# A change to a kernel

A Trainium2 kernel in raw Bass. Each change is traced through the code before it is run; then its result is given, and at the end why.

## The inputs

The reference program's inputs, by name, type and shape:

~~~text
x: float32 [3125, 256]
src: int32 [50000]
dst: int32 [50000]
edge_attr_32: float32 [50000, 32]
L0_gnn_W_down: float32 [64, 256]
L0_gnn_b_down: float32 [64]
L0_gnn_W_time: float32 [64, 32]
L0_gnn_b_time: float32 [64]
L0_gnn_W_fusion: float32 [64, 128]
L0_gnn_b_fusion: float32 [64]
L0_gnn_W_up: float32 [256, 64]
L0_gnn_b_up: float32 [256]
L0_ffn_router_w: float32 [32, 256]
L0_ffn_router_b: float32 [32]
L0_ffn_W1: float32 [32, 256, 64]
L0_ffn_b1: float32 [32, 64]
L0_ffn_W2: float32 [32, 64, 256]
L0_ffn_b2: float32 [32, 256]
~~~

## The kernel

This version passes the check below. Parts that the changes do not touch are left out, as marked.

~~~python
from contextlib import ExitStack
import numpy as np
import concourse.bass as bass
from concourse import mybir
P = 128
NODES, CH, EDGES, ED = 3125, 256, 50000, 32
AD = 64
EXPERTS = 32
NB = -(-NODES // P)
CHUNKS, PAIRS, BATCH = 7, 4, 7
CT = PAIRS * 2 * BATCH
ET = CHUNKS * CT
GRP, GRPS = 4, 5
PIECE = GRPS * GRP
ST = PAIRS * PIECE
assert ET * P >= EDGES and ST >= CT + NB - 1 and ST <= P
ROW = AD + 2
PER_BANK, SLOT = 7, 72
BANK = 512
XT = NB + EXPERTS - 1
PRE = 5
NG = NB // PRE
PRE_HALVES = range(0, 2), range(2, PRE)
assert NB % PRE == 0
UP = AD + EXPERTS + 1
RING = 8
TROW = CH + 2
NO_NODE = NB * P - 1
assert NO_NODE >= NODES
EPS = 1e-5
f32, bf16, i32, u32 = mybir.dt.float32, mybir.dt.bfloat16, mybir.dt.int32, mybir.dt.uint32
ALU, ACT = mybir.AluOpType, mybir.ActivationFunctionType
AXX = mybir.AxisListType.X
ds = bass.ds
class Count:
    def __init__(self, eng, sem):
        self.eng, self.sem, self.n = eng, sem, 0
    def after(self, ins):
        ins.then_inc(self.sem, 1)
        self.n = self.n + 1
        self.eng.wait_ge(self.sem, self.n)
    def loop(self, i, start, stop, steps, body):
        n0 = self.n
        self.n = n0 + (i - start) * steps
        base = self.n
        body(i)
        self.n = n0 + (stop - start) * steps
def program(nc, x, src, attr_3, attr_1, wd_t, bd, wt_t, bt, wf_t, bf, wu_t, bu, wu_b, rw_t, rb, w1, b1, w2, b2, out):
    ctx = ExitStack()
    with ctx:
        def sb(name, shape, dt=f32):
            return ctx.enter_context(nc.sbuf_tensor(name, shape, dt))
        def sem(name):
            return ctx.enter_context(nc.semaphore(name))
        edges_sorted = nc.dram_tensor("edges_sorted", (CHUNKS * P * ST, ROW), f32, kind="Internal").ap()
        tokens = nc.dram_tensor("tokens", (NB * P, TROW), f32, kind="Internal").ap()
        table = sb("table", [1, CHUNKS + 1, P], i32)
        ident = sb("ident", [P, P])
        ones = sb("ones", [P, P])
        before = sb("before", [P, P])
# ... lines 61 to 80 left out
        pos_h = sb("pos_h", [P, CT], i32)
        pos_l = sb("pos_l", [P, CT], i32)
        cend = sb("cend", [P, EXPERTS + 1])
        cnt = sb("cnt", [P, EXPERTS])
        nt_i = sb("nt_i", [P, EXPERTS], i32)
        nt = sb("nt", [P, EXPERTS])
        tend = sb("tend", [P, EXPERTS])
        base = sb("base", [P, EXPERTS])
        le = sb("le", [P, EXPERTS])
        off = sb("off", [P, 1])
        attr_sb = sb("attr_sb", [3 * ED + 1, 2, 3 * P])
        ring = sb("ring", [P, 2, BATCH * ROW])
        idx_ring = sb("idx_ring", [P, 2, BATCH], u32)
        edges_sb = sb("edges_sb", [P, 2, PIECE * ROW])
        node_oh = sb("node_oh", [P, GRPS, GRP * P])
        bt_sb = sb("bt_sb", [1, AD])
        wd_sb = sb("wd_sb", [P, 2, AD + EXPERTS])
        bd_sb = sb("bd_sb", [AD, 1])
        wt_sb = sb("wt_sb", [3 * ED + 1, 3 * AD])
        wf_sb = sb("wf_sb", [P, AD])
        bf_sb = sb("bf_sb", [AD, 1])
        wu_sb = sb("wu_sb", [UP, CH + 2 * EXPERTS])
        wub_sb = sb("wub_sb", [P, 2, UP])
        rw_sb = sb("rw_sb", [P, 2, EXPERTS])
        rwc = wd_sb[:, :, AD:AD + EXPERTS]
        rb_sb = sb("rb_sb", [P, EXPERTS])
        b1_sb = sb("b1_sb", [P, EXPERTS * AD])
        w1_sb = sb("w1_sb", [P, EXPERTS * 2 * AD])
        w2_sb = sb("w2_sb", [AD + 1, EXPERTS * CH])
        token = sb("token", [P, NB, TROW])
        xs = token[:, :, 0:CH]
        nrm = sb("nrm", [P, PRE, CH])
        tmean = sb("tmean", [P, NB * AD])
        combT = sb("combT", [P, NB * P])
        mean5 = sb("mean5", [P, PRE, 2 * AD])
        stats = sb("stats", [P, PRE, 6])
        mv5 = sb("mv5", [P, PRE, 2])
        mv = sb("mv", [P, NB, 2])
        rstd = sb("rstd", [P, NB])
        gain = sb("gain", [P, NB])
        rcount = sb("rcount", [P, NB])
        xT = sb("xT", [P, 3, 2 * P])
        lgT_all = sb("lgT_all", [P, NB * P])
        lgT = lgT_all[0:AD + EXPERTS, :]
        fT = sb("fT", [UP, PRE * P])
        hT = sb("hT", [AD + 1, 2 * P])
        parts = sb("parts", [P, NB, 2 * EXPERTS])
        logits_sb = parts[:, :, EXPERTS:2 * EXPERTS]
        top = sb("top", [P, NB])
        from_last = sb("from_last", [P, EXPERTS])
        hid = sb("hid", [P, 2, AD])
        tok_in = sb("tok_in", [P, RING, TROW])
        place_oh = combT[:, 0:NB * P // 2].bitcast(bf16)
        tok_res = combT[:, 0:RING * CH].rearrange("p (r c) -> p r c", r=RING)
        lefts = lgT_all[:, 0:NB * XT].bitcast(bf16).rearrange("p (b k t) -> p b k t", b=NB, k=2)
        perm = sb("perm", [P, XT], u32)
        perm_f = sb("perm_f", [P, XT])
        sums = ctx.enter_context(nc.psum_tensor("sums", [P, 4 * BANK], f32))
        tfp = ctx.enter_context(nc.psum_tensor("tfp", [P, 2 * BANK], f32))
        trp = ctx.enter_context(nc.psum_tensor("trp", [P, BANK], f32))
        mmp = ctx.enter_context(nc.psum_tensor("mmp", [P, BANK], f32))
        banks = [sums[:, k * BANK:(k + 1) * BANK] for k in range(4)]
        tf_p = [tfp[:, h * BANK:(h + 1) * BANK] for h in range(2)]
        HALF = PRE * P // 2
        fused_p = [mmp[0:AD, 0:HALF], trp[0:AD, 0:HALF]]
        up_p = [banks[r % 4][:, 0:CH + 2 * EXPERTS] for r in range(PRE)]
        rw_sum, wur_p = banks[2][:, 0:EXPERTS], banks[3][0:UP, 0:EXPERTS]
        perm_p = trp[:, 0:2 * XT]
        nf_p = banks[0][0:AD + EXPERTS, 0:P]
        tok_p = [b[:, 0:2 * P] for b in tf_p]
        hid_p = [b[:, 0:AD] for b in (mmp, trp)]
        hT_p = [b[0:AD, 0:P] for b in banks[2:4]]
# ... lines 153 to 155 left out
        consts = sem("consts")
        ones_set = sem("ones_set")
        src_in, x_in, gw_in, mw_in, late_in = sem("src_in"), sem("x_in"), sem("gw_in"), sem("mw_in"), sem("late_in")
        cleared = sem("cleared")
# ... lines 160 to 171 left out
        tr_done, tr_copied, nf_done, nf_ready = sem("tr_done"), sem("tr_copied"), sem("nf_done"), sem("nf_ready")
        mean_ready, mt_done, mt_copied, fu_done, fu_ready, up_done, x1_ready = (
            sem("mean_ready"), sem("mt_done"), sem("mt_copied"), sem("fu_done"), sem("fu_ready"), sem("up_done"), sem("x1_ready"))
        tok_built, tok_normed, tok_out = sem("tok_built"), sem("tok_normed"), sem("tok_out")
        rw_summed, rwc_ready, wur_done, wur_ready = sem("rw_summed"), sem("rwc_ready"), sem("wur_done"), sem("wur_ready")
# ... lines 177 to 183 left out
        started = {f: 1 for f in (*ring_ready, tr_copied, nf_ready, tr_done, fu_ready, x1_ready, up_done,
                                  mt_done, lg_kept, lg_ready)}
        started |= {f: 2 for f in oh_used}
        def settled(eng):
            eng.sem_inc(passed[eng.engine], 1)
        passed = {eng.engine: sem(f"passed_{name}") for name, eng in
                  (("dve", nc.vector), ("pool", nc.gpsimd), ("pe", nc.tensor))}
        def expert_steps(eng, step, group=None, after=3):
            def steps(t, n=RING):
                for r in range(n):
                    if r % 4 == 0:
                        values = (group(t + r),) if group else ()
                    step(t + r, r, *values)
            steps(0)
            steps(RING)
            with eng.Fori(2, XT // RING) as m:
                steps(m * RING)
            steps(XT, after)
        LATE = 4 + 4 * 3
        block = ctx.enter_context(nc.Block())
        @block.sync
        def _(sp):
            sp.dma_start(src_i[:, :], src.rearrange("(p t) -> p t", p=P)).then_inc(src_in, 16)
            def clear(c, i):
                dst = edges_sorted[:, :].rearrange("(c p j) f -> c p (j f)", c=CHUNKS, p=P)
                sp.dma_start(dst[ds(c, 1), :, i * PIECE * ROW:(i + 1) * PIECE * ROW].rearrange("o p n -> (o p) n"),
                             empty_row[:, :]).then_inc(cleared, 16)
            def attributes(q, first=False):
                for h in range(2):
                    if not first:
                        sp.wait_ge(tf_done[h], q)
                    sp.dma_start(attr_sb[0:3 * ED, h, 0:2 * P], attr_3[:, ds((2 * q + h) * 2 * P, 2 * P)]).then_inc(attr_in[h], 16)
                    sp.dma_start(attr_sb[0:ED, h, 2 * P:3 * P], attr_1[:, ds((2 * q + h) * P, P)]).then_inc(attr_in[h], 16)
            def load_piece(c, i):
                if i == 0:
                    for h in range(2):
                        sp.wait_ge(scattered[h], BATCH * 16 * PAIRS * (c + 1))
                sp.wait_ge(oh_used[-1], 1 + PAIRS * c + i)
                sp.dma_start(edges_sb[:, i % 2, :], edges_sorted[:, :].rearrange("(c p j) f -> c p (j f)", c=CHUNKS, p=P)
                             [ds(c, 1), :, i * PIECE * ROW:(i + 1) * PIECE * ROW].rearrange("o p n -> (o p) n")
                             ).then_inc(edges_in[i % 2], 16)
# ... lines 225 to 254 left out
            def stage(s, ahead=None, first=False, last=False):
                for i in range(PAIRS):
                    if i == PAIRS - 1 and not last or i < PAIRS - 1 and not first:
                        attributes(PAIRS * s + i + 1)
                    if ahead:
                        ahead(s, i)
                    if i == 0:
                        load_piece(s - 1, 0)
                        load_piece(s - 1, 1)
                    elif i < PAIRS - 1:
                        load_piece(s - 1, i + 1)
            def clear_next(s, i):
                if i == 0:
                    sp.wait_ge(cleared, 16 * PAIRS * (s + 2))
                clear(s + 2, i)
            def share(s, i):
                clear_next(s, i)
                if i == 0:
                    n = EXPERTS // 4 * 2 * AD
                    sp.dma_start(w1_sb[:, ds((s - 1) * n, n)], w1[:, ds((s - 1) * n, n)]).then_inc(late_in, 16)
                elif i == 1:
                    n = EXPERTS // 4 * CH
                    sp.dma_start(w2_sb[0:AD, ds((s - 1) * n, n)], w2[:, ds((s - 1) * n, n)]).then_inc(late_in, 16)
                    sp.dma_start(w2_sb[AD:AD + 1, ds((s - 1) * n, n)], b2[:, ds((s - 1) * n, n)]).then_inc(late_in, 16)
            stage(1, share, first=True)
            with sp.Fori(2, CHUNKS - 2) as s:
                stage(s, share)
            stage(CHUNKS - 2)
            stage(CHUNKS - 1, last=True)
            for i in range(PAIRS):
                load_piece(CHUNKS - 1, i)
            with sp.Fori(0, NG) as g:
                sp.wait_ge(tok_built, 2 * (g + 1))
                sp.wait_ge(x1_ready, 1 + PRE * (g + 1))
# ... lines 289 to 291 left out
        def _(pool):
# ... lines 293 to 299 left out
            pool.iota(part_i[:, :], pattern=[[1, 1]], base=0, channel_multiplier=1).then_inc(consts, 1)
            pool.memset(ident[:, :], 0.0).then_inc(pool_step, 1)
            pool.memset(before[:, :], 0.0).then_inc(pool_step, 1)
            pool.wait_ge(pool_step, 4)
            pool.affine_select(out=before[:, :], in_=before[:, :], compare_op=ALU.is_ge, fill=1.0,
                               base=0, pattern=[[-1, P]], channel_multiplier=1).then_inc(consts, 1)
            pool.affine_select(out=ident[:, :], in_=ident[:, :], compare_op=ALU.not_equal, fill=1.0,
                               base=0, pattern=[[-1, P]], channel_multiplier=1).then_inc(consts, 1)
            with pool.Fori(0, CHUNKS) as s:
                pool.wait_ge(cleared, 16 * PAIRS * (s + 1))
                settled(pool)
                with pool.Fori(0, PAIRS) as i:
                    for h in range(2):
                        pool.wait_ge(ring_ready[h], 1 + 3 * (PAIRS * s + i + 1))
# ... lines 314 to 318 left out
            pool.wait_ge(perm_ready, 1)
            pool.wait_ge(tok_out, 16 * NG)
            def gather(t):
                pool.indirect_dma_start(tok_in[:, t % RING, :], None, tokens[:, :],
                                        bass.IndirectOffsetOnAxis(ap=perm[:, t:t + 1], axis=0)).then_inc(tok_loaded[t % RING], 16)
# ... lines 324 to 335 left out
        def _(act):
            def batches(q, first=False, between=lambda h: None):
                for h in range(2):
                    act.wait_ge(tf_done[h], q + 1)
                    if not first:
                        act.wait_ge(scattered[h], BATCH * 16 * q)
                    r = ring[:, h, :].rearrange("p (j f) -> p j f", f=ROW)
                    act.activation(r[:, :, 0:AD], tfp[:, h * BANK:h * BANK + BATCH * AD].rearrange("p (j f) -> p j f", f=AD),
                                   ACT.Relu).then_inc(ring_ready[h], 1)
                    act.activation(r[:, :, ROW - 1], lo[:, ds((2 * q + h) * BATCH, BATCH)], ACT.Copy).then_inc(ring_ready[h], 1)
                    act.activation(idx_ring[:, h, :], rows_i[:, ds((2 * q + h) * BATCH, BATCH)], ACT.Copy
                                   ).then_inc(ring_ready[h], 1)
                    between(h)
            def stdev(ready, blocks):
                act.wait_ge(var_ready, ready)
                act.activation(rstd[:, blocks], mv[:, blocks, 1], ACT.Sqrt, bias=epsb[:, 0:1]).then_inc(std_ready, 1)
            def stdev_x1(g):
                stdev(NG + g + 1, ds(g * PRE, PRE))
            act.wait_ge(ones_set, 1)
            act.wait_ge(rows_ready, 1)
            def prepare_group(g):
                def norm(r):
                    act.wait_ge(tr_done, 1 + g * PRE + r + 1)
                    act.activation(xT[:, r % 3, :], trp[:, 0:2 * P], ACT.Copy).then_inc(tr_copied, 1)
                def features(r):
                    b = g * PRE + r
                    act.wait_ge(nf_done, b + 1)
                    act.activation(combT[0:AD, ds(b * P, P)], nf_p[0:AD, :], ACT.Relu, bias=bd_sb[:, 0:1]).then_inc(nf_ready, 1)
                    act.activation(lgT[AD:AD + EXPERTS, ds(b * P, P)], nf_p[AD:AD + EXPERTS, :], ACT.Copy).then_inc(lg_kept, 1)
                def half(h):
                    if h == 0:
                        norm(0)
                    for r in PRE_HALVES[h]:
                        if r + 1 < PRE:
                            norm(r + 1)
                        features(r)
                return half
            batches(0, first=True)
            batches(1)
            stdev(NG, slice(0, NB))
            act.wait_ge(mw_in, 16 * 6)
            with act.Fori(2, PAIRS) as i:
                batches(i, between=prepare_group(i - 2))
            act.wait_ge(rows_ready, 2)
            batches(PAIRS, between=prepare_group(2))
            batches(PAIRS + 1, between=prepare_group(3))
            batches(PAIRS + 2, between=prepare_group(4))
            batches(PAIRS + 3)
            act.wait_ge(rows_ready, 3)
            batches(2 * PAIRS)
            with act.Fori(2, CHUNKS - 1) as s:
                with act.Fori(0, PAIRS - 1) as i:
                    batches(PAIRS * s + i + 1)
                act.wait_ge(rows_ready, s + 2)
                batches(PAIRS * (s + 1))
            with act.Fori(PAIRS * (CHUNKS - 1) + 1, PAIRS * CHUNKS) as q:
                batches(q)
            act.wait_ge(late_in, 16 * LATE)
            act.wait_ge(lg_kept, 1 + NB)
            def means_transposed(g):
                act.wait_ge(mt_done, 1 + g + 1)
                act.activation(combT[AD:P, ds(g * PRE * P, 4 * P)], tf_p[0][AD:P, :], ACT.Copy).then_inc(mt_copied, 1)
                act.activation(combT[AD:P, ds((g * PRE + 4) * P, P)], tf_p[1][AD:P, 0:P], ACT.Copy).then_inc(mt_copied, 1)
            def fused(g):
                act.wait_ge(fu_done, g + 1)
                act.wait_ge(up_done, 1 + PRE * g)
                act.activation(fT[AD:AD + EXPERTS, :], lgT[AD:AD + EXPERTS, ds(g * (PRE * P), PRE * P)], ACT.Copy).then_inc(fu_ready, 1)
                for k, half in enumerate(fused_p):
                    act.activation(fT[0:AD, k * HALF:(k + 1) * HALF], half, ACT.Relu, bias=bf_sb[:, 0:1]).then_inc(fu_ready, 1)
            means_transposed(0)
            fused(0)
            means_transposed(1)
            with act.Fori(1, NG - 1) as g:
                fused(g)
                means_transposed(g + 1)
                stdev_x1(g - 1)
            fused(NG - 1)
            stdev_x1(NG - 2)
            stdev_x1(NG - 1)
            def step(t, r):
                h = r % 2
                if not (isinstance(t, int) and t >= XT):
                    act.wait_ge(tok_tr, t + 1)
                    if not (isinstance(t, int) and t < 2):
                        act.wait_ge(hid_done, t - 1)
                    act.activation(xT[:, h, :], tok_p[h], ACT.Copy).then_inc(tok_trc, 1)
                j = t - 2
                if not (isinstance(t, int) and (j < 0 or j >= XT)):
                    act.wait_ge(ht_done, j + 1)
                    if not (isinstance(t, int) and j < 2):
                        act.wait_ge(o_done, j - 1)
                    act.activation(hT[0:AD, h * P:(h + 1) * P], hT_p[h], ACT.Relu).then_inc(ht_ready, 1)
            expert_steps(act, step)
        @block.vector
        def _(dve):
            st = Count(dve, dve_step)
            V = nc.vector
            dve.wait_ge(consts, 3)
            V.memset(wt_sb[:, :], 0.0).then_inc(wt_zero, 1)
            V.memset(wu_sb[:, :], 0.0).then_inc(wu_zero, 1)
            V.memset(ones[:, :], 1.0).then_inc(dve_step, 1)
            V.memset(attr_sb[3 * ED:3 * ED + 1, :, :], 1.0).then_inc(dve_step, 1)
            V.memset(ring[:, :, :].rearrange("p h (j f) -> p h j f", f=ROW)[:, :, :, AD], 1.0).then_inc(dve_step, 1)
            V.memset(hT[AD:AD + 1, :], 1.0).then_inc(dve_step, 1)
            V.memset(epsb[:, :], EPS).then_inc(dve_step, 1)
            V.memset(cend[:, 0:1], 0.0).then_inc(dve_step, 1)
            V.memset(slot_w[:, :], float(SLOT)).then_inc(dve_step, 1)
            V.tensor_copy(iota[:, :], iota_i[:, :]).then_inc(dve_step, 1)
            V.tensor_copy(part[:, :], part_i[:, :]).then_inc(dve_step, 1)
            st.n = 9
            dve.wait_ge(dve_step, st.n)
            V.memset(slot_w[:, PER_BANK - 1:NB:PER_BANK], float(BANK - (PER_BANK - 1) * SLOT)).then_inc(ones_set, 1)
            dve.wait_ge(ones_set, 1)
            V.memset(mean5[:, :, :], 0.0).then_inc(ones_set, 1)
            V.memset(fT[UP - 1:UP, :], 1.0).then_inc(ones_set, 1)
            V.tensor_scalar(blocks_left[:, :], iota[:, 0:NB], -1.0, float(NB - 1), ALU.mult, ALU.add).then_inc(ones_set, 1)
            V.tensor_scalar(parts_left[:, :], part[:, :], -1.0, float(P - 1), ALU.mult, ALU.add).then_inc(ones_set, 1)
            V.tensor_scalar(from_last[:, :], iota[:, 0:EXPERTS], -1.0, float(EXPERTS), ALU.mult, ALU.add).then_inc(ones_set, 1)
            dve.wait_ge(src_in, 16)
            st.after(V.tensor_scalar(tmp_i[:, :], src_i[:, :], 7, None, ALU.logical_shift_right))
            st.after(V.tensor_copy(blk[:, :], tmp_i[:, :]))
            st.after(V.tensor_scalar(tmp_i[:, :], src_i[:, :], P - 1, None, ALU.bitwise_and))
            st.after(V.tensor_copy(lo[:, :], tmp_i[:, :]))
            flat = lambda a: a.rearrange("p b t -> p (b t)")
            def ranking(key, n, w, c, row_of, weight, last, table_out):
                oh = flat(onehot[:, :, :])[:, 0:w * n].rearrange("p (b t) -> p b t", t=n)
                cu = flat(cum[:, :, :])[:, 0:w * n].rearrange("p (b t) -> p b t", t=n)
                def count():
                    st.after(V.tensor_tensor(oh, key.rearrange("p (o t) -> p o t", o=1).to_broadcast([P, w, n]),
                                             iota[:, 0:w].rearrange("p (b o) -> p b o", o=1).to_broadcast([P, w, n]),
                                             ALU.is_equal))
                    st.after(V.tensor_tensor_scan(flat(cu), ones[:, 0:1].to_broadcast([P, w * n]), flat(oh), 0.0,
                                                  ALU.mult, ALU.add))
                    st.after(V.tensor_copy(cend[:, 1:w + 1], cu[:, :, n - 1]))
                    V.tensor_tensor(cnt[:, 0:w], cend[:, 1:w + 1], cend[:, 0:w], ALU.subtract).then_inc(cnt_ready, 1)
                def place():
                    dve.wait_ge(cnt_sum, c + 1)
                    st.after(V.tensor_scalar(nt_i[:, 0:w], total_p[:, 0:w], float(P - 1), None, ALU.add))
                    st.after(V.tensor_scalar(nt_i[:, 0:w], nt_i[:, 0:w], 7, None, ALU.logical_shift_right))
                    st.after(V.tensor_copy(nt[:, 0:w], nt_i[:, 0:w]))
                    st.after(V.tensor_tensor_scan(tend[:, 0:w], ones[:, 0:1].to_broadcast([P, w]), nt[:, 0:w], 0.0,
                                                  ALU.mult, ALU.add))
                    st.after(V.tensor_tensor(base[:, 0:w], tend[:, 0:w], nt[:, 0:w], ALU.subtract))
                    st.after(V.scalar_tensor_tensor(base[:, 0:w], base[:, 0:w], float(P), before_p[:, 0:w], ALU.mult, ALU.add))
                    st.after(V.scalar_tensor_tensor(base[:, 0:w], base[:, 0:w], -1.0, cend[:, 0:w], ALU.add, ALU.subtract))
                    st.after(V.tensor_scalar(le[:, 0:w], tend[:, 0:w], part[:, 0:1], None, ALU.is_le))
                    st.after(V.tensor_tensor(le[:, 0:w], le[:, 0:w], weight, ALU.mult))
                    V.reduce_sum(off[:, :], le[:, 0:w], axis=AXX).then_inc(off_ready, 1)
                    st.after(V.tensor_tensor(cu, cu, base[:, 0:w].rearrange("p (b o) -> p b o", o=1).to_broadcast([P, w, n]),
                                             ALU.add))
                    st.after(V.tensor_tensor(cu, cu, oh, ALU.mult))
                    st.after(V.reduce_sum(pos[:, 0:n], cu.rearrange("p b t -> p t b"), axis=AXX))
                    row_of()
                def tabulate():
                    dve.wait_ge(off_row, c + 1)
                    V.tensor_scalar(table_out, table_p, last, None, ALU.min).then_inc(table_ready, 1)
                return count, place, tabulate
            def rank_edges(c):
                def rows():
                    st.after(V.tensor_copy(pos_i[:, :], pos[:, 0:CT]))
                    st.after(V.tensor_scalar(pos_h[:, :], pos_i[:, :], 7, None, ALU.logical_shift_right))
                    st.after(V.tensor_scalar(pos_l[:, :], pos_i[:, :], P - 1, None, ALU.bitwise_and))
                    st.after(V.tensor_scalar(pos_l[:, :], pos_l[:, :], float(ST), None, ALU.mult))
                    st.after(V.tensor_tensor(pos[:, 0:CT], pos_l[:, :], pos_h[:, :], ALU.add))
                    V.tensor_tensor(rows_i[:, ds(c * CT, CT)], pos[:, 0:CT], chunk_base[:, ds(c, 1)].to_broadcast([P, CT]),
                                    ALU.add).then_inc(rows_ready, 1)
                return ranking(blk[:, ds(c * CT, CT)], CT, NB, c, rows, slot_w[:, :], float(4 * BANK),
                               table[0:1, ds(c, 1), :].rearrange("a o t -> a (o t)"))
            st.after(V.tensor_scalar(chunk_base[:, :], iota[:, 0:CHUNKS], float(P * ST), None, ALU.mult))
            n0 = st.n
            for part_of_it in rank_edges(0):
# ... lines 507 to 511 left out
            for k in range(2):
                V.scalar_tensor_tensor(rwc[:, k, :], rw_sum, -1.0 / CH, rw_sb[:, k, :], ALU.mult, ALU.add).then_inc(rwc_ready, 1)
            dve.wait_ge(x_in, 16)
            def block_stats(b, r):
                settled(dve)
                V.bn_stats(stats[:, r, :], xs[:, ds(b, 1), :].rearrange("p o c -> p (o c)")).then_inc(dve_step, 1)
            def group_stats(g):
                st.n = st.n + PRE
                dve.wait_ge(dve_step, st.n)
                settled(dve)
                for r in range(PRE):
                    V.bn_aggr(mv5[:, r, :], stats[:, r, :]).then_inc(dve_step, 1)
                st.n = st.n + PRE
                dve.wait_ge(dve_step, st.n)
                V.tensor_copy(mv[:, ds(PRE * g, PRE), :], mv5[:, :, :]).then_inc(var_ready, 1)
            with dve.Fori(0, NG) as g:
                def all_stats(g):
                    for r in range(PRE):
                        block_stats(PRE * g + r, r)
                    group_stats(g)
                st.loop(g, 0, NG, 2 * PRE, all_stats)
            dve.wait_ge(std_ready, 1)
            st.after(V.tensor_scalar(gain[:, :], rstd[:, :], 1.0, None, ALU.add))
# ... lines 535 to 537 left out
            V.tensor_copy(wu_sb[:, CH:CH + EXPERTS], wur_p).then_inc(wur_ready, 1)
            V.tensor_copy(wu_sb[AD:AD + EXPERTS, CH + EXPERTS:CH + 2 * EXPERTS], ident[AD:AD + EXPERTS, AD:AD + EXPERTS]
                          ).then_inc(wur_ready, 1)
            def normed(to, b, ready):
                xb = xs[:, ds(b, 1), :].rearrange("p o c -> p (o c)")
                V.tensor_scalar(to, xb, mv[:, ds(b, 1), 0], rstd[:, ds(b, 1)], ALU.subtract, ALU.mult).then_inc(ready, 1)
                return xb
            with dve.Fori(0, NG) as g:
                def norm(g):
                    dve.wait_ge(tr_done, 1 + PRE * g)
                    for r in range(PRE):
                        normed(nrm[:, r, :], PRE * g + r, xn_ready)
                    dve.wait_ge(xn_ready, PRE * g + PRE)
                    group = xs[:, ds(PRE * g, PRE), :]
                    st.after(V.tensor_tensor(group, group, nrm[:, :, :], ALU.add))
                st.loop(g, 0, NG, 1, norm)
            for part_of_it in rank_edges(2):
                part_of_it()
            def node_onehots(c, i):
                n = PAIRS * c + i
                dve.wait_ge(edges_in[i % 2], 16 * (PAIRS // 2 * c + i // 2 + 1))
                for r in range(GRPS):
                    dve.wait_ge(oh_used[r], 2 + n)
                    rows = edges_sb[:, i % 2, r * GRP * ROW:(r + 1) * GRP * ROW].rearrange("p (j f) -> p j f", f=ROW)
                    V.tensor_tensor(node_oh[:, r, :].rearrange("p (j n) -> p j n", n=P),
                                    rows[:, :, ROW - 1:ROW].to_broadcast([P, GRP, P]),
                                    iota[:, :].rearrange("p (o n) -> p o n", o=1).to_broadcast([P, GRP, P]),
                                    ALU.is_equal).then_inc(oh_ready[r], 1)
            with dve.Fori(1, CHUNKS - 2) as s:
                def mid(s):
                    parts = rank_edges(s + 2)
                    for i in range(PAIRS):
                        node_onehots(s - 1, i)
                        if i < len(parts):
                            parts[i]()
                st.loop(s, 1, CHUNKS - 2, steps, mid)
            for c in range(CHUNKS - 3, CHUNKS):
                for i in range(PAIRS):
                    node_onehots(c, i)
            for r in range(GRPS):
                dve.wait_ge(oh_used[r], 2 + PAIRS * CHUNKS)
            dve.wait_ge(nf_ready, 1 + NB)
            for k in range(4):
                a, z = k * PER_BANK, min(NB, (k + 1) * PER_BANK)
                sl = slots[:, k, 0:(z - a) * SLOT].rearrange("p (b f) -> p b f", f=SLOT)
                st.after(V.tensor_scalar(rcount[:, a:z], sl[:, :, AD], 1.0, None, ALU.max))
            st.after(V.reciprocal(rcount[:, :], rcount[:, :]))
            for k in range(4):
                a, z = k * PER_BANK, min(NB, (k + 1) * PER_BANK)
                sl = slots[:, k, 0:(z - a) * SLOT].rearrange("p (b f) -> p b f", f=SLOT)
                st.after(V.tensor_tensor(tmean[:, a * AD:z * AD].rearrange("p (b f) -> p b f", f=AD), sl[:, :, 0:AD],
                                         rcount[:, a:z].rearrange("p (b o) -> p b o", o=1).to_broadcast([P, z - a, AD]),
                                         ALU.mult))
            def means(g):
                dve.wait_ge(mt_done, 1 + g)
                V.tensor_copy(mean5[:, :, AD:2 * AD], tmean[:, ds(g * PRE * AD, PRE * AD)].rearrange("p (b f) -> p b f", f=AD)
                              ).then_inc(mean_ready, 1)
            def add_group(g):
                for r in range(PRE):
                    b = PRE * g + r
                    xb = xs[:, ds(b, 1), :].rearrange("p o c -> p (o c)")
                    dve.wait_ge(up_done, 1 + b + 1)
                    lg = parts[:, ds(b, 1), :].rearrange("p o e -> p (o e)")
                    V.tensor_tensor(xb, xb, up_p[r][:, 0:CH], ALU.add).then_inc(x1_ready, 1)
                    V.tensor_copy(lg, up_p[r][:, CH:CH + 2 * EXPERTS]).then_inc(lg_ready, 1)
                    dve.wait_ge(x1_ready, 1 + b + 1)
                    block_stats(b, r)
                group_stats(g)
            def route_group(g):
                blocks = ds(PRE * g, PRE)
                lg = parts[:, blocks, EXPERTS:2 * EXPERTS]
                by_block = lambda a: a[:, blocks].rearrange("p (b o) -> p b o", o=1).to_broadcast([P, PRE, EXPERTS])
                by_expert = lambda a: a[:, :].rearrange("p (o e) -> p o e", o=1).to_broadcast([P, PRE, EXPERTS])
                dve.wait_ge(std_ready, 1 + g + 1)
                st.after(V.reciprocal(rstd[:, blocks], rstd[:, blocks]))
                V.tensor_copy(token[:, blocks, CH:CH + 1], mv[:, blocks, 0:1]).then_inc(tok_built, 1)
                V.tensor_copy(token[:, blocks, CH + 1:CH + 2], rstd[:, blocks].rearrange("p (b o) -> p b o", o=1)
                              ).then_inc(tok_built, 1)
                dve.wait_ge(lg_ready, 1 + PRE * (g + 1))
                st.after(V.tensor_tensor(lg, lg, by_block(gain), ALU.mult))
                st.after(V.tensor_tensor(lg, lg, parts[:, blocks, 0:EXPERTS], ALU.add))
                st.after(V.tensor_tensor(lg, lg, by_block(rstd), ALU.mult))
                st.after(V.tensor_tensor(lg, lg, by_expert(rb_sb), ALU.add))
                settled(dve)
                st.after(V.reduce_max(top[:, blocks], lg, axis=AXX))
                st.after(V.tensor_tensor(lg, lg, by_block(top), ALU.is_equal))
                st.after(V.tensor_tensor(lg, lg, by_expert(from_last), ALU.mult))
                settled(dve)
                st.after(V.reduce_max(top[:, blocks], lg, axis=AXX))
                st.after(V.tensor_scalar(blk[:, blocks], top[:, blocks], -1.0, float(EXPERTS), ALU.mult, ALU.add))
            ROUTE_STEPS = 10
            means(0)
            means(1)
            add_group(0)
            with dve.Fori(1, NG - 1) as g:
                def step(g):
                    means(g + 1)
                    add_group(g)
                    route_group(g - 1)
                st.loop(g, 1, NG - 1, 2 * PRE + ROUTE_STEPS, step)
            route_group(NG - 2)
            add_group(NG - 1)
            route_group(NG - 1)
            def tokens_of_tiles():
                st.after(V.tensor_copy(pos_i[:, 0:NB], pos[:, 0:NB]))
                st.after(V.tensor_scalar(pos_h[:, 0:NB], pos_i[:, 0:NB], 7, None, ALU.logical_shift_right))
                st.after(V.tensor_scalar(pos_l[:, 0:NB], pos_i[:, 0:NB], P - 1, None, ALU.bitwise_and))
                in_tile = lambda a: a[:, 0:NB].rearrange("p (b o) -> p b o", o=1)
                first, second = lefts[:, :, 0, :], lefts[:, :, 1, :]
                st.after(V.tensor_tensor(first, in_tile(pos_h).to_broadcast([P, NB, XT]),
                                         iota[:, 0:XT].rearrange("p (o t) -> p o t", o=1).to_broadcast([P, NB, XT]), ALU.is_equal))
                V.tensor_scalar(second, first, parts_left[:, 0:1], None, ALU.mult).then_inc(oh_built, 1)
                dve.wait_ge(oh_built, 1)
                V.tensor_tensor(first, first, in_tile(blocks_left).to_broadcast([P, NB, XT]), ALU.mult).then_inc(oh_built, 1)
                for g in range(NG):
                    a = g * PRE
                    V.tensor_tensor(place_oh[:, a * P:(a + PRE) * P].rearrange("p (b j) -> p b j", j=P),
                                    pos_l[:, a:a + PRE].rearrange("p (b o) -> p b o", o=1).to_broadcast([P, PRE, P]),
                                    iota[:, :].rearrange("p (o j) -> p o j", o=1).to_broadcast([P, PRE, P]),
                                    ALU.is_equal).then_inc(oh_built, 1)
            for part_of_it in ranking(blk[:, 0:NB], NB, EXPERTS, CHUNKS, tokens_of_tiles, ones[:, 0:EXPERTS], float(EXPERTS - 1),
                                      table[0:1, CHUNKS, :]):
                part_of_it()
            dve.wait_ge(perm_summed, 1)
            st.after(V.tensor_scalar(perm_f[:, :], perm_p[:, 0:XT], -float(P), float(NO_NODE), ALU.mult, ALU.add))
            V.tensor_tensor(perm[:, :], perm_f[:, :], perm_p[:, XT:2 * XT], ALU.subtract).then_inc(perm_ready, 1)
            dve.wait_ge(late_in, 16 * LATE)
            dve.wait_ge(tr_done, 1 + NB)
            dve.wait_ge(table_ready, CHUNKS + 1)
            def tile_expert(t):
                fixed = isinstance(t, int)
                first = max(0, t - 2) if fixed else t - 2
                n = min(4, XT - first) if fixed else 4
                _, e = nc.values_load_multi_w_load_instructions(
                    table[0:1, CHUNKS, ds(first, n)], engines=[mybir.EngineType.DVE], min_val=0, max_val=EXPERTS - 1,
                    skip_runtime_bounds_check_because="clamped to the last expert")
                lead = t - first if fixed else 2
                return {k - lead: v for k, v in enumerate(e)}
            def step(t, r, expert):
                fixed = isinstance(t, int)
                if not (fixed and t >= XT):
                    dve.wait_ge(tok_loaded[r], 2 * (t - r) + 16)
                    if not (fixed and t < 4):
                        dve.wait_ge(tok_tr, t - 3)
                    V.tensor_scalar(nrm[:, r % 4, :], tok_in[:, r, 0:CH], tok_in[:, r, CH:CH + 1], tok_in[:, r, CH + 1:CH + 2],
                                    ALU.subtract, ALU.mult).then_inc(tok_normed, 1)
                j = t - 2
                if not (fixed and (j < 0 or j >= XT)):
                    dve.wait_ge(hid_done, j + 1)
                    if not (fixed and j < 2):
                        dve.wait_ge(ht_done, j - 1)
                    V.tensor_tensor(hid[:, r % 2, :], hid_p[r % 2], b1_sb[:, ds(expert[r % 4 - 2] * AD, AD)], ALU.add
                                    ).then_inc(hid_ready, 1)
                j, r = t - 4, (r - 4) % RING
                if not (fixed and (j < 0 or j >= XT)):
                    dve.wait_ge(o_done, j + 1)
                    if not (fixed and j < RING):
                        dve.wait_ge(stored[r], 2 * (j - r))
                    V.scalar_tensor_tensor(tok_res[:, r, 0:CH], res_p[r % 2], 0.0, tok_in[:, r, 0:CH], ALU.max, ALU.add
                                           ).then_inc(o_ready, 1)
            expert_steps(dve, step, tile_expert, 4)
        @block.tensor
        def _(pe):
            T = nc.tensor
            def rank_sums(c, w):
                pe.wait_ge(cnt_ready, c + 1)
                T.matmul(before_p[:, 0:w], before[:, :], cnt[:, 0:w], start=True, stop=True)
                T.matmul(total_p[:, 0:w], ones[:, :], cnt[:, 0:w], start=True, stop=True).then_inc(cnt_sum, 1)
            def rank_row(c):
                pe.wait_ge(off_ready, c + 1)
                T.matmul(table_p, off[:, 0:1], ident[:, :], start=True, stop=True).then_inc(off_row, 1)
            def time_features(q, between=lambda h: None):
                for h in range(2):
                    pe.wait_ge(attr_in[h], 32 * (q + 1))
                    pe.wait_ge(ring_ready[h], 1 + 3 * q)
                    for a in range(2):
                        T.matmul(tf_p[h][:, a * 3 * AD:(a + 1) * 3 * AD], attr_sb[:, h, a * P:(a + 1) * P], wt_sb[:, :],
                                 start=True, stop=True)
                    last = T.matmul(tf_p[h][:, 6 * AD:7 * AD], attr_sb[0:ED, h, 2 * P:3 * P], wt_sb[0:ED, 0:AD],
                                    start=True, stop=False)
                    last = T.matmul(tf_p[h][:, 6 * AD:7 * AD], ones[0:1, :], bt_sb[:, :], start=False, stop=True)
                    last.then_inc(tf_done[h], 1)
                    between(h)
            def reduce_piece(c, i):
                pe.wait_ge(edges_in[i % 2], 16 * (PAIRS // 2 * c + i // 2 + 1))
                for r in range(GRPS):
                    t0 = i * PIECE + r * GRP
                    _, place = nc.values_load_multi_w_load_instructions(
                        table[0:1, ds(c, 1), t0:t0 + GRP].rearrange("a o t -> a (o t)"), engines=[mybir.EngineType.PE],
                        min_val=0, max_val=3 * BANK + 4 * SLOT,
                        skip_runtime_bounds_check_because="a sum of slot widths up to the spare slot")
                    pe.wait_ge(oh_ready[r], c * PAIRS + i + 1)
                    for j in range(GRP):
                        a = (r * GRP + j) * ROW
                        last = T.matmul(sums[:, ds(place[j], AD + 1)], node_oh[:, r, j * P:(j + 1) * P],
                                        edges_sb[:, i % 2, a:a + AD + 1], start=False, stop=True, skip_group_check=True)
                    last.then_inc(oh_used[r], 1)
            pe.wait_ge(consts, 5)
            pe.wait_ge(ones_set, 1)
            pe.wait_ge(gw_in, 16 * 7)
            rank_sums(0, NB)
# ... lines 739 to 744 left out
            def prepare_group(g):
                def transposed(r):
                    b = g * PRE + r
                    pe.wait_ge(xn_ready, b + 1)
                    pe.wait_ge(tr_copied, 1 + b)
                    for k in range(2):
                        last = T.transpose(trp[:, k * P:(k + 1) * P], nrm[:, r, k * P:(k + 1) * P], ident[:, :])
                    last.then_inc(tr_done, 1)
                def features(r):
                    b = g * PRE + r
                    pe.wait_ge(tr_copied, 1 + b + 1)
                    pe.wait_ge(nf_ready, 1 + b)
                    pe.wait_ge(lg_kept, 1 + b)
                    for k in range(2):
                        last = T.matmul(nf_p, wd_sb[:, k, :], xT[:, r % 3, k * P:(k + 1) * P], start=(k == 0), stop=(k == 1))
                    last.then_inc(nf_done, 1)
                def half(h):
                    if h == 0:
                        transposed(0)
                    for r in PRE_HALVES[h]:
                        if r + 1 < PRE:
                            transposed(r + 1)
                        features(r)
# ... lines 768 to 775 left out
            last.then_inc(wur_done, 1)
            with pe.Fori(0, PRE - 1) as g:
                time_features(g + 3, between=prepare_group(g))
            last_group = prepare_group(PRE - 1)
            last_group(0)
            rank_sums(2, NB)
            last_group(1)
            rank_row(2)
            time_features(PAIRS + PRE - 2)
            pe.wait_ge(nf_ready, 1 + NB)
            pe.wait_ge(lg_kept, 1 + NB)
            pe.wait_ge(wur_ready, 2)
            for k in range(4):
                T.matmul(slots[:, k, :], zrow[:, 0:P], zrow[:, :], start=True, stop=True)
            def stage(s, ranks=True, ahead=0, last=False):
                for i in range(PAIRS):
                    if i >= ahead and not (last and i == PAIRS - 1):
                        time_features(s * PAIRS + i + 1)
                    if i == 0:
                        pe.wait_ge(table_ready, s)
                    if i == 2 and ranks:
                        rank_row(s + 2)
                    reduce_piece(s - 1, i)
                    if i == 0 and ranks:
                        rank_sums(s + 2, NB)
            stage(1, ahead=3)
            with pe.Fori(2, CHUNKS - 2) as s:
                stage(s)
            stage(CHUNKS - 2, ranks=False)
            stage(CHUNKS - 1, ranks=False, last=True)
            pe.wait_ge(table_ready, CHUNKS)
            for i in range(PAIRS):
                reduce_piece(CHUNKS - 1, i)
            pe.wait_ge(late_in, 16 * LATE)
            def mean_rows(g):
                pe.wait_ge(mean_ready, g + 1)
                for r in range(PRE):
                    to = tf_p[r // 4][:, r % 4 * P:(r % 4 + 1) * P]
                    last = T.transpose(to, mean5[:, r, :], ident[:, :])
                last.then_inc(mt_done, 1)
            def fuse(g):
                pe.wait_ge(mt_copied, 2 * g + 2)
                pe.wait_ge(fu_ready, 1 + 3 * g)
                for k in range(2):
                    last = T.matmul(fused_p[k], wf_sb[:, :], combT[:, ds(g * (PRE * P) + k * HALF, HALF)], start=True, stop=True)
                last.then_inc(fu_done, 1)
            def up(g):
                pe.wait_ge(fu_ready, 1 + 3 * g + 3)
                for r in range(PRE):
                    if r in (0, 4):
                        pe.wait_ge(x1_ready, 1 + PRE * g + r // 4)
                        pe.wait_ge(lg_ready, 1 + PRE * g + r // 4)
                    T.matmul(up_p[r], fT[:, r * P:(r + 1) * P], wu_sb[:, :], start=True, stop=True).then_inc(up_done, 1)
            mean_rows(0)
            with pe.Fori(0, NG - 1) as g:
                fuse(g)
                mean_rows(g + 1)
                up(g)
            fuse(NG - 1)
            up(NG - 1)
            pe.wait_ge(x1_ready, 1 + NB)
            pe.wait_ge(lg_ready, 1 + NB)
            rank_sums(CHUNKS, EXPERTS)
            rank_row(CHUNKS)
            for b in range(NB):
                if b % PRE == 0:
                    pe.wait_ge(oh_built, 2 + b // PRE + 1)
                last = T.matmul(perm_p, place_oh[:, b * P:(b + 1) * P], lefts[:, b, :, :].rearrange("p k t -> p (k t)"),
                                start=(b == 0), stop=(b == NB - 1))
            last.then_inc(perm_summed, 1)
            pe.wait_ge(perm_ready, 1)
            pe.wait_ge(table_ready, CHUNKS + 1)
            def tile_experts(t):
                fixed = isinstance(t, int)
                first = max(0, t - 3) if fixed else t - 3
                n = min(6, XT - first) if fixed and t >= XT else 6
                _, e = nc.values_load_multi_w_load_instructions(
                    table[0:1, CHUNKS, ds(first, n)], engines=[mybir.EngineType.PE], min_val=0, max_val=EXPERTS - 1,
                    skip_runtime_bounds_check_because="clamped to the last expert")
                lead = t - first if fixed else 3
                return {k - lead: v for k, v in enumerate(e)}
            def step(t, r, expert):
                fixed = isinstance(t, int)
                h, o = r % 2, (r + 1) % 2
                if not (fixed and t >= XT):
                    pe.wait_ge(tok_normed, t + 1)
                    if not (fixed and t < 2):
                        pe.wait_ge(tok_trc, t - 1)
                    for k in range(2):
                        last = T.transpose(tok_p[h][:, k * P:(k + 1) * P], nrm[:, r % 4, k * P:(k + 1) * P], ident[:, :])
                    last.then_inc(tok_tr, 1)
                j = t - 1
                if not (fixed and (j < 0 or j >= XT)):
                    e = expert[r % 4 - 1]
                    pe.wait_ge(tok_trc, j + 1)
                    if not (fixed and j < 2):
                        pe.wait_ge(hid_ready, j - 1)
                    for k in range(2):
                        last = T.matmul(hid_p[o], xT[:, o, k * P:(k + 1) * P], w1_sb[:, ds(e * (2 * AD) + k * AD, AD)],
                                 start=(k == 0), stop=(k == 1))
                    last.then_inc(hid_done, 1)
                j = t - 2
                if not (fixed and (j < 0 or j >= XT)):
                    pe.wait_ge(hid_ready, j + 1)
                    if not (fixed and j < 2):
                        pe.wait_ge(ht_ready, j - 1)
                    settled(pe)
                    T.transpose(hT_p[h], hid[:, h, :], ident[:, :]).then_inc(ht_done, 1)
                j = t - 3
                if not (fixed and (j < 0 or j >= XT)):
                    e = expert[r % 4 - 3]
                    pe.wait_ge(ht_ready, j + 1)
                    if not (fixed and j < 2):
                        pe.wait_ge(o_ready, j - 1)
                    T.matmul(res_p[o], hT[:, o * P:(o + 1) * P], w2_sb[:, ds(e * CH, CH)], start=True, stop=True
                             ).then_inc(o_done, 1)
            expert_steps(pe, step, tile_experts)
_ARGS = ["x", "src", "attr_3", "attr_1", "wd_t", "bd", "wt_t", "bt", "wf_t", "bf", "wu_t", "bu", "wu_b", "rw_t", "rb", "w1", "b1", "w2", "b2"]
def kernel(**inputs):
    import concourse.bacc as bacc
    from concourse.bass_utils import run_bass_kernel_spmd
    a = {k: np.ascontiguousarray(v) for k, v in inputs.items()}
# ... lines 898 to 923 left out
    for name in _ARGS:
        maps[f"{name}_dram"] = arrays[name]
        aps.append(nc.dram_tensor(f"{name}_dram", arrays[name].shape, mybir.dt.from_np(arrays[name].dtype),
                                  kind="ExternalInput").ap())
    out = nc.dram_tensor("out_dram", (NODES, CH), f32, kind="ExternalOutput").ap()
# ... lines 929 to 932 left out
~~~

## The check

Each version is built for the chip and then run in the instruction-level simulator with its race detector on. The run must end, and the outputs must be finite and agree with the reference within bounds. A version can fail by a data race, a semaphore race, a deadlock, NaN or inf, wrong values, a read of memory that it has not written, or a refusal by the build. The simulator fills memory that was never written with NaN and refuses most reads of bytes that still belong to an earlier tile.

## Change 1, to the kernel above

~~~diff
--- before.py
+++ after.py
@@ -112,7 +112,6 @@
         nrm = sb("nrm", [P, PRE, CH])
         tmean = sb("tmean", [P, NB * AD])
         combT = sb("combT", [P, NB * P])
-        mean5 = sb("mean5", [P, PRE, 2 * AD])
         stats = sb("stats", [P, PRE, 6])
         mv5 = sb("mv5", [P, PRE, 2])
         mv = sb("mv", [P, NB, 2])
@@ -394,8 +393,8 @@
             act.wait_ge(lg_kept, 1 + NB)
             def means_transposed(g):
                 act.wait_ge(mt_done, 1 + g + 1)
-                act.activation(combT[AD:P, ds(g * PRE * P, 4 * P)], tf_p[0][AD:P, :], ACT.Copy).then_inc(mt_copied, 1)
-                act.activation(combT[AD:P, ds((g * PRE + 4) * P, P)], tf_p[1][AD:P, 0:P], ACT.Copy).then_inc(mt_copied, 1)
+                act.activation(combT[AD:P, ds(g * PRE * P, 4 * P)], tf_p[0][0:AD, :], ACT.Copy).then_inc(mt_copied, 1)
+                act.activation(combT[AD:P, ds((g * PRE + 4) * P, P)], tf_p[1][0:AD, 0:P], ACT.Copy).then_inc(mt_copied, 1)
             def fused(g):
                 act.wait_ge(fu_done, g + 1)
                 act.wait_ge(up_done, 1 + PRE * g)
@@ -446,7 +445,6 @@
             dve.wait_ge(dve_step, st.n)
             V.memset(slot_w[:, PER_BANK - 1:NB:PER_BANK], float(BANK - (PER_BANK - 1) * SLOT)).then_inc(ones_set, 1)
             dve.wait_ge(ones_set, 1)
-            V.memset(mean5[:, :, :], 0.0).then_inc(ones_set, 1)
             V.memset(fT[UP - 1:UP, :], 1.0).then_inc(ones_set, 1)
             V.tensor_scalar(blocks_left[:, :], iota[:, 0:NB], -1.0, float(NB - 1), ALU.mult, ALU.add).then_inc(ones_set, 1)
             V.tensor_scalar(parts_left[:, :], part[:, :], -1.0, float(P - 1), ALU.mult, ALU.add).then_inc(ones_set, 1)
@@ -585,13 +583,9 @@
             for k in range(4):
                 a, z = k * PER_BANK, min(NB, (k + 1) * PER_BANK)
                 sl = slots[:, k, 0:(z - a) * SLOT].rearrange("p (b f) -> p b f", f=SLOT)
-                st.after(V.tensor_tensor(tmean[:, a * AD:z * AD].rearrange("p (b f) -> p b f", f=AD), sl[:, :, 0:AD],
+                V.tensor_tensor(tmean[:, a * AD:z * AD].rearrange("p (b f) -> p b f", f=AD), sl[:, :, 0:AD],
                                          rcount[:, a:z].rearrange("p (b o) -> p b o", o=1).to_broadcast([P, z - a, AD]),
-                                         ALU.mult))
-            def means(g):
-                dve.wait_ge(mt_done, 1 + g)
-                V.tensor_copy(mean5[:, :, AD:2 * AD], tmean[:, ds(g * PRE * AD, PRE * AD)].rearrange("p (b f) -> p b f", f=AD)
-                              ).then_inc(mean_ready, 1)
+                                         ALU.mult).then_inc(mean_ready, 1)
             def add_group(g):
                 for r in range(PRE):
                     b = PRE * g + r
@@ -626,12 +620,9 @@
                 st.after(V.reduce_max(top[:, blocks], lg, axis=AXX))
                 st.after(V.tensor_scalar(blk[:, blocks], top[:, blocks], -1.0, float(EXPERTS), ALU.mult, ALU.add))
             ROUTE_STEPS = 10
-            means(0)
-            means(1)
             add_group(0)
             with dve.Fori(1, NG - 1) as g:
                 def step(g):
-                    means(g + 1)
                     add_group(g)
                     route_group(g - 1)
                 st.loop(g, 1, NG - 1, 2 * PRE + ROUTE_STEPS, step)
@@ -808,10 +799,13 @@
                 reduce_piece(CHUNKS - 1, i)
             pe.wait_ge(late_in, 16 * LATE)
             def mean_rows(g):
-                pe.wait_ge(mean_ready, g + 1)
+                pe.wait_ge(mean_ready, min(-(-PRE * (g + 1) // PER_BANK), 4))
+                if g:
+                    pe.wait_ge(mt_copied, 2 * g)
                 for r in range(PRE):
-                    to = tf_p[r // 4][:, r % 4 * P:(r % 4 + 1) * P]
-                    last = T.transpose(to, mean5[:, r, :], ident[:, :])
+                    to = tf_p[r // 4][0:AD, r % 4 * P:(r % 4 + 1) * P]
+                    a = (PRE * g + r) * AD
+                    last = T.transpose(to, tmean[:, a:a + AD], ident[:, :])
                 last.then_inc(mt_done, 1)
             def fuse(g):
                 pe.wait_ge(mt_copied, 2 * g + 2)
@@ -820,6 +814,7 @@
                     last = T.matmul(fused_p[k], wf_sb[:, :], combT[:, ds(g * (PRE * P) + k * HALF, HALF)], start=True, stop=True)
                 last.then_inc(fu_done, 1)
             def up(g):
+                pe.wait_ge(mean_ready, 4)
                 pe.wait_ge(fu_ready, 1 + 3 * g + 3)
                 for r in range(PRE):
                     if r in (0, 4):
@@ -827,7 +822,7 @@
                         pe.wait_ge(lg_ready, 1 + PRE * g + r // 4)
                     T.matmul(up_p[r], fT[:, r * P:(r + 1) * P], wu_sb[:, :], start=True, stop=True).then_inc(up_done, 1)
             mean_rows(0)
-            with pe.Fori(0, NG - 1) as g:
+            for g in range(NG - 1):
                 fuse(g)
                 mean_rows(g + 1)
                 up(g)
~~~

### Trace

1. Hunks in order.
(a) `mean5`, 2560 bytes per partition of SBUF, is removed.
(b) `means_transposed` reads `tf_p[0][0:AD, :]` and `tf_p[1][0:AD, 0:P]` instead of partitions `AD:P`; it still writes `combT[AD:P]`.
(c) The memset of `mean5` goes, and with it one increment of `ones_set`.
(d) The four `tmean` instructions lose `st.after` and now increment `mean_ready`; `means(g)` goes, with its wait on `mt_done`.
(e) The calls of `means` go.
(f) `mean_rows` waits on `mean_ready` by bank and on `mt_copied`, and transposes `tmean[:, a:a + AD]` into `tf_p[..][0:AD, ..]`.
(g) `up` gains `pe.wait_ge(mean_ready, 4)`.
(h) PE's `Fori` becomes a Python loop.

2. Hunk (a). Does any printed line still name `mean5`? Its declaration, memset, copy and transpose read were the four places, and all are replaced. No printed alias is cut from it. Left-out lines 61 to 80 and 153 to 155 cannot be checked.

3. Hunk (c), the count on `ones_set`. The total was 6: `slot_w`, `mean5`, `fT`, `blocks_left`, `parts_left`, `from_last`. It is now 5. Printed waits are `act.wait_ge(ones_set, 1)`, `dve.wait_ge(ones_set, 1)` and `pe.wait_ge(ones_set, 1)`. All three ask for 1, which the `slot_w` memset supplies before the removed line. A wait for 6 in a left-out line would hang, but none is printed.

4. The `fT` ones row is written by that DVE memset and read by PE in `up`. Did the removed code carry that order? PE meets many later DVE increments first, such as `mean_ready`. The Trainium skill states the VectorE queue is strict FIFO, and between that memset and `tmean` DVE runs through `st.after` waits, so `mean_ready` still stands behind it.

5. Hunk (d), the writes. Sizes: NB = 25, PRE = 5, NG = 5, PER_BANK = 7. For k = 0..3 the `tmean` writes cover blocks 0-6, 7-13, 14-20 and 21-24. Increment k+1 of `mean_ready` comes on completion of write k, so a value of n means that the first n pieces have landed.
PE's wait is `min(-(-PRE * (g + 1) // PER_BANK), 4)`. Python reads it as the negative of `(-5*(g+1))//7`, a ceiling:
g=0: -5//7 = -1, so 1; blocks 0-4 lie in piece 0.
g=1: -10//7 = -2, so 2; blocks 5-9 lie in pieces 0 and 1.
g=2: -15//7 = -3, so 3; blocks 10-14 lie in pieces 1 and 2.
g=3: -20//7 = -3, so 3; blocks 15-19 lie in piece 2.
g=4: -25//7 = -4, so 4; blocks 20-24 lie in pieces 2 and 3.
Every block is covered. The largest wait is 4, equal to the increments that exist.

6. Source and destination of the transposes. Block b has its means at columns b*64 to b*64+63; `a = (PRE * g + r) * AD` gives exactly that, with last value 24*64 = 1536 and end 1600 = NB*AD. The input is [128, 64] and the output [64, 128], the shape that `T.transpose(hT_p[h], hid[:, h, :], ident[:, :])` also uses. For r = 0..3 the columns are 0, 128, 256 and 384 of `tf_p[0]`; for r = 4 they are 0..127 of `tf_p[1]`. Each output is fp32 within one 2 KiB bank. A later transpose that clears written bits in the same bank leaves the data of the earlier ones, as the Trainium skill's PSUM page states.

7. Hunk (b). Is the row meaning preserved? Before, columns 64..127 of `mean5` became partitions 64..127. Now feature f becomes partition f of `tf_p`, and ACT writes it to partition 64+f of `combT`, the same place. The widths agree: 512 columns into `4 * P`, then 128 into `P`. Input starts at partition 0 and output at 64, 64 partitions each. The Trainium skill describes each operand as having its own start address with one channel count; it names no demand that ACT's input and output start on the same partition. The printed ACT copies all have equal starts, so this is the new kind of access, and some risk stays with it. Both starts are quadrant boundaries and neither range runs past 128.

8. The removed `dve.wait_ge(mt_done, 1 + g)` protected `mean5` from being overwritten before PE had read it. `tmean` is written once and no printed line overwrites it, so no such hazard remains. Did the wait order anything else on DVE? `add_group(g)` has its own `up_done` waits. The later writes of `place_oh` over `combT` and `lefts` over `lgT_all` come after `add_group(NG - 1)`, hence after all of PE's `up`. PE's `fuse` precedes `up` in program order, and `up` waits on `fu_ready`, which ACT increments after its `fused` reads. That stands without `mt_done`.

9. PSUM reuse of `sums`. `up_p` uses `banks[r % 4]`, the banks that the `tmean` instructions read through `slots`. At `up(0)` PE previously had `mean_ready` from `means`, issued after settled `tmean` steps. Now `mean_rows(1)` alone gives only 2, leaving banks 2 and 3 possibly being read by DVE. `pe.wait_ge(mean_ready, 4)` in `up` precedes the first matmul into any of them. Between `mean_rows(0)` and there, PE writes only `tfp`, `mmp` and `trp`. The `rcount` reads were earlier under `st.after`.

10. Reuse of `tf_p`. `mean_rows(g+1)` waits `mt_copied` 2(g+1). ACT increments twice per group after its reads, so g=1 needs 2, g=4 needs 8; `fuse(g)` has already waited the same value. For `mean_rows(0)` the earlier reader is ACT's last `batches`. PE passed `edges_in` for the last chunk; its load waited on `scattered`, and each scatter waited on `ring_ready`, which follows those reads. Part of that scatter code is left out, but the printed chain does not use `means`.

11. `Count` without the four `st.after`. `self.n` and the increments on `dve_step` both fall by 4. `st.loop` takes `n0` from the current value, and its step 2*5+10 counts `group_stats` and `route_group` only; `means` never incremented `dve_step`. No mismatch.
DVE's next instructions after `tmean` read neither `tmean` nor write `rcount`, so no same-engine read needed the dropped waits.

12. Hunk (h). The loop runs g = 0..3, then `fuse(4)` and `up(4)`, the same order as before. A Python `min` and column index need an integer g, which it now is; `ds` with an integer is used elsewhere.

13. Deadlock check. PE `mean_rows(0)` needs DVE piece 0; ACT `means_transposed(0)` needs `mt_done` 2, the start 1 plus PE's first. `fuse(0)` needs `mt_copied` 2. `mean_rows(1)` needs `mean_ready` 2; `up(0)` needs 4 and `fu_ready` 4 from ACT's `fused(0)`. DVE issues all four pieces before its first `up_done` wait. In the middle trip g=2, `fuse(2)` needs `mt_copied` 6, given by `means_transposed(2)` in ACT's trip 1, which comes after `fused(1)`, whose need is `fu_done` 2. The last trip, `up(4)`, needs `fu_ready` 16 and the x1 counts from `add_group(3)`. No cycle appears.

14. Weighing. No fault was met. The riskiest new accesses are the PE writes to `sums` in `up(0)` while later `tmean` pieces may still be reading, closed by `pe.wait_ge(mean_ready, 4)`, and ACT's move from partitions 0-63 to 64-127, which has in-range quadrant starts and no stated prohibition. The forecast is that the version passes.

Verdict before the run: it passes the check (chance of passing: 88 in 100).

### Result

The version passed the check.

## Why change 1 passed

A near version failed with a data race:

~~~text
PsumBankConflict: PSUM bank conflict (core 0): PE WRITE(sums) and the earlier DVE READ(sums) both use PSUM bank 2, partitions 0-31, and nothing orders them: the earlier instruction is DVE instruction #428 and engine PE is only synchronized with DVE instructions through #427.
Prior Instruction I-2394 : DVE TensorTensor out=[dt.float32@tmean_set+896:[[1600, 128], [1, 448]]] in=[dt.float32@sums_set+1024:[[2048, 128], [72, 7], [1, 64]], dt.float32@rcount_set+14:[[25, 128], [1, 7], [0, 64]]] op=AluOpType.mult  update:S[mean_ready]++1
[cut]
~~~

From that version to this one:

~~~diff
--- before.py
+++ after.py
@@ -815,4 +815,5 @@
                 last.then_inc(fu_done, 1)
             def up(g):
+                pe.wait_ge(mean_ready, 4)
                 pe.wait_ge(fu_ready, 1 + 3 * g + 3)
                 for r in range(PRE):
~~~

The riskiest place is PSUM reuse between DVE and PE. The four `tmean` instructions read banks 0 to 3 of `sums` through `slots`, and `up` writes the same banks through `up_p`, `banks[r % 4]`.

In the kernel before, `means(0)` came after all four `st.after` waits, so one `mean_ready` meant that every read had finished. Now each piece increments `mean_ready` itself. Before `up(0)`, `mean_rows(0)` has waited for 1 and `mean_rows(1)` for 2, so only banks 0 and 1 are released. The waits on `x1_ready` and `lg_ready` at r = 0 ask for 1, which `started` already supplies.

The near version lacked `pe.wait_ge(mean_ready, 4)` in `up`. Its message names a DVE read at `sums_set+1024`, which is 2*512, bank 2, writing `tmean_set+896`, which is 14*64, the piece k = 2. PE was ordered only through #427, likely the piece k = 1. The PE write is not named by id; it is likely `up(0)` at r = 2. The added wait for 4 covers all pieces before the first write.

The rule comes from the message, and the Trainium skill's PSUM page agrees: accesses by two engines to one bank and quadrant need an order.

On a chip. No chip run of this version is shown, and a pass in the simulator leaves that open.

The trace in hindsight. The forecast was right. Step 9 decided it: it found that `mean_rows(1)` gives only 2 and that the wait for 4 in `up` closes banks 2 and 3. The near run confirms that reading.

Step 13 is incomplete in "the x1 counts from `add_group(3)`". They reach 21, while `up(4)` at r = 4 asks for 1 + 20 + 1 = 22, which `add_group(4)` supplies after its first block. There is still no cycle, since that block needs only the first `up_done` of `up(4)`. The step also leaves out that `fused(1)` waits for `up_done` 6, which `up(0)` supplies before `fuse(1)` in PE's order, so this adds no cycle.

The pass settles, for the simulator, step 7's doubt about ACT reading partitions 0-63 and writing 64-127. Steps 2, 3 and 10 touched left-out lines.

To carry over. When one completion signal sent after several PSUM reads is split into one signal per read, recount what each later writer of those banks has waited for, and make it wait for the last read before its first write there.
